# A change to a kernel

A Trainium2 kernel in raw Bass. Each change is traced through the code before it is run; then its result is given, and at the end why.

## The inputs

The reference program's inputs, by name, type and shape:

~~~text
x: float32 [3125, 256]
src: int32 [103125]
dst: int32 [103125]
edge_attr_2: float32 [103125, 2]
edge_type_16: int32 [103125]
L0_gnn_W_forward: float32 [64, 256]
L0_gnn_W_reverse: float32 [64, 256]
L0_gnn_attn_forward: float32 [1, 4, 64]
L1_gnn_W_self: float32 [256, 256]
L1_gnn_W_neigh: float32 [256, 256]
L2_gnn_Wf: float32 [16, 256, 256]
L2_gnn_Wb: float32 [16, 256, 256]
L2_gnn_loop_weight: float32 [256, 256]
L2_gnn_forward_bias: float32 [256]
L2_gnn_backward_bias: float32 [256]
L2_gnn_self_bias: float32 [256]
L3_gnn_W_P_w: float32 [256, 128]
L3_gnn_W_P_b: float32 [128]
L3_gnn_W_pos: float32 [1, 128]
L3_gnn_q1: float32 [128, 128]
L3_gnn_k1: float32 [128, 128]
L3_gnn_v1: float32 [128, 128]
L3_gnn_ln1_s: float32 [128]
L3_gnn_ln1_b: float32 [128]
L3_gnn_q2: float32 [128, 128]
L3_gnn_k2: float32 [128, 128]
L3_gnn_v2: float32 [128, 128]
L3_gnn_ln2_s: float32 [128]
L3_gnn_ln2_b: float32 [128]
L3_gnn_inv_w: float32 [128, 256]
L3_gnn_inv_b: float32 [256]
~~~

## The kernel

This version passes the check below. Parts that the changes do not touch are left out, as marked.

~~~python
import struct
from contextlib import ExitStack
import concourse.bass as bass
from concourse import mybir
def gnn_program(nc, x, src, dst, src_real, etype, attr, wf, wr, wft, wrt, attnt, w_self, w_neigh, rel_f, rel_b, loop_w,
                bias_f, bias_b, bias_self, wp, wp_b, w_pos, q1, k1, v1, ln1_s, ln1_b, q2, k2, v2, ln2_s, ln2_b,
                inv_w, inv_b, out, layers=4):
    f32, i32 = mybir.dt.float32, mybir.dt.int32
    ALU, ACT, AX = mybir.AluOpType, mybir.ActivationFunctionType, mybir.AxisListType
    P = 128
    N, C = 3125, 256
    NP = x.shape[0]
    NB = NP // P
# ... lines 14 to 43 left out
    with ctx:
# ... lines 45 to 49 left out
        def sem(name):
            if name not in sems:
                sems[name] = ctx.enter_context(nc.semaphore(name))
            return sems[name]
        def after(eng, name, value):
            if not (isinstance(value, int) and value <= 0):
                eng.wait_ge(sem(name), value)
# ... lines 57 to 75 left out
        acc = sb("acc", [P, 6600])
# ... lines 77 to 80 left out
        xts = sb("xts", [P, 5, 256])
# ... lines 82 to 84 left out
        ident = sb("ident", [P, P])
# ... lines 86 to 107 left out
        ps = ctx.enter_context(nc.psum_tensor("ps", [P, 8, 512], f32))
# ... lines 109 to 126 left out
        key_i = acc[:, 0:EC].bitcast(i32)
        kb_i = acc[:, EC:2 * EC].bitcast(i32)
        other_i = acc[:, 3 * EC:4 * EC].bitcast(i32)
        etype_i = acc[:, 4 * EC:5 * EC].bitcast(i32)
        prod = acc[:, 5 * EC:6 * EC]
# ... lines 132 to 134 left out
        scratch_gd = [acc[:, i * EC:(i + 1) * EC] for i in (2, 3, 4, 6)]
# ... lines 136 to 164 left out
        tab1 = acc[:, 0:5 * 512]
# ... lines 166 to 189 left out
        decoded.append(xts[:, 1:5, :].rearrange("p a b -> p (a b)")[:, 0:T].bitcast(i32))
# ... lines 191 to 255 left out
        def adder(dve, s, block, n, width, before=None):
            of_tile = tile_blocks(block, n, mybir.EngineType.DVE)
            sums, adds = G // SUMS[s], G // ADDS[s]
            def add(k):
# ... lines 260 to 266 left out
                added = nc.vector.tensor_tensor(acc[:, bass.ds(b * width, width)], acc[:, bass.ds(b * width, width)],
# ... lines 268 to 313 left out
        def dense_act(act, s):
            src_sb, width, _ = DENSE[s]
            def stage_block(it, j):
                nc.scalar.activation(xs[:, j, 0:width], src_sb[:, bass.ds((5 * it + j) * width, width)],
                                     ACT.Copy).then_inc(sem("block_xs"), 1)
            def body(it, more=True):
                for j in range(5):
                    after(act, "block_out", first[s] + 5 * it + j - 4)
                    after(act, "block_tr", first[s] + 5 * it + j + 1)
                    nc.scalar.activation(xts[:, j, 0:width], ps[:, j % 2, 0:width], ACT.Copy)\
# ... lines 324 to 326 left out
                if s == "d0":
                    for j in range(5):
                        after(act, "block_out", first[s] + 5 * it + j + 1)
                        nc.scalar.activation(
                            node_sc[:, bass.ds(5 * it + j, 1), :, :].rearrange("p b w a -> p (b w) a"),
                            ps[:, 2 + j, 0:2 * ROW0].rearrange("p (w c) -> p w c", w=2)[:, :, F0:ROW0], ACT.Copy)\
                            .then_inc(sem("d0_sc"), 1)
                        nc.scalar.activation(tab0[:, bass.ds((5 * it + j) * (2 * ROW0), 2 * ROW0)], ps[:, 2 + j, 0:2 * ROW0],
                                             ACT.Copy).then_inc(sem("block_ev"), 1)
# ... lines 336 to 342 left out
        def dense_pe(pe, s, weights):
            _, width, wide = DENSE[s]
            kin = width // P
            def product(it, j):
                after(pe, "block_xt", first[s] + 5 * it + j + 1)
                after(pe, "block_ev", first[s] + 5 * it + j - 4)
                for k in range(kin):
                    last = nc.tensor.matmul(ps[:, 2 + j, 0:wide], xts[:, j, k * P:(k + 1) * P],
                                            weights[:, k, 0:wide], start=(k == 0), stop=(k == kin - 1))
                last.then_inc(sem("block_out"), 1)
            def body(it):
                for j in range(5):
                    after(pe, "block_xs", first[s] + 5 * it + j + 1)
                    after(pe, "block_xt", first[s] + 5 * it + j - (1 if j else 0))
                    for k in range(kin):
                        last = nc.tensor.transpose(ps[:, j % 2, k * P:(k + 1) * P], xs[:, j, k * P:(k + 1) * P],
                                                   ident[:, :])
# ... lines 360 to 568 left out
        def all_max_dve(dve, name, out, link):
# ... lines 570 to 572 left out
            link(nc.vector.tensor_scalar(small[0:HEADS, 16:16 + HEADS], ident[0:HEADS, 0:HEADS], small[0:HEADS, 8:9], None, ALU.mult))
# ... lines 574 to 576 left out
        def all_max_pe(pe, name):
            pe.wait_ge(sem("all_max"), ALL_MAX[name])
            nc.tensor.transpose(ps[0:HEADS, 7, 0:P], small[:, 0:HEADS], ident[:, :]).then_inc(sem("all_max_rows"), 1)
# ... lines 580 to 584 left out
        def e0_act(act, s):
            def reverse(n, h):
                after(act, of(s, "e0_ms"), n - R + 1)
                after(act, of(s, f"rows_ready{h}"), gathered(s, n, h))
                for k in range(G):
                    last = nc.scalar.activation(lin0[:, h, k, :], rows4[:, h, k, ROW0:2 * ROW0], ACT.Copy,
                                                scale=slots_d[:, bass.ds(n * (G * KD) + (k * KD + 4), 1)])
                last.then_inc(sem(of(s, "e0_reverse")), 1)
            def exponents(n, h):
# ... lines 594 to 598 left out
                for k in range(G):
                    for a in range(HEADS_DVE, HEADS):
                        last = nc.scalar.activation(msgA[:, h, k, a * F0:(a + 1) * F0], ms0[:, h, k, 0:F0], ACT.Copy,
# ... lines 602 to 631 left out
                nc.vector.tensor_tensor(ms0[:, h, :, :], rows4[:, h, :, 0:ROW0], bc(rec[:, :, 3:4], [P, G, ROW0]), ALU.mult)
                add(0)
                after(dve, of(s, "e0_reverse"), n + 1)
                dve.drain()
                nc.vector.tensor_tensor(ms0[:, h, :, :], ms0[:, h, :, :], lin0[:, h, :, :], ALU.add)\
                    .then_inc(sem(of(s, "e0_ms")), 1)
                if s == "e0":
                    nc.vector.tensor_tensor(rec[:, :, 2], rec[:, :, 2], tile_block[:, bass.ds(n * G, G)], ALU.subtract)
                after(dve, of(s, "e0_ms"), n + 1)
                own = ms0[:, h, :, F0:ROW0]
                raw = raw0.rearrange("p (g a) -> p g a", a=HEADS)
                nc.vector.scalar_tensor_tensor(raw, own, 0.2, own, ALU.mult, ALU.max)
                add(1)
                dve.drain()
                nc.vector.tensor_tensor(sc0[:, h, :].rearrange("p (g a) -> p g a", a=HEADS), raw,
                                        bc(shift.unsqueeze(1), [P, G, HEADS]), ALU.subtract).then_inc(sem(of(s, "e0_scores")), 1)
                after(dve, of(s, "group_sum"), n - R + 1)
                places = bc(rec[:, :, 2:3], [P, G, P])
                heres = bc(iota[:, :].unsqueeze(1), [P, G, P])
                nc.vector.tensor_tensor(onehot[:, h, 0:G // 2, :], heres[:, 0:G // 2, :], places[:, 0:G // 2, :], ALU.is_equal)
                add(2)
                nc.vector.tensor_tensor(onehot[:, h, G // 2:G, :], heres[:, G // 2:G, :], places[:, G // 2:G, :], ALU.is_equal)
                if h == R - 1:
                    dve.drain()
                    nc.vector.tensor_tensor(max0[:, :], max0[:, :], sc0.rearrange("p r w -> p (r w)"), ALU.max)
                add(3)
            def finish():
                weighted(NG - 1, (NG - 1) % R)
                add_group(dve, s, block_d, NG - 2, W0D)
                add_group(dve, s, block_d, NG - 1, W0D)
                dve.wait_ge(sem(of(s, "group_added")), NG)
            return step, finish
        CHUNKS = [(0, 2), (2, 5), (5, 10), (10, 15), (15, 20), (20, 25)]
        CHUNK_OF = [c for c, (a, b) in enumerate(CHUNKS) for _ in range(a, b)]
        STARTS = {a: c for c, (a, b) in enumerate(CHUNKS)}
        LASTS = {b - 1: c for c, (a, b) in enumerate(CHUNKS)}
        STRETCH = {"t2": 0, "t3": 1, "t4": 2}
        NORMED = {"t0": 0, "t1": 1, "t2": 2, "t3": 3, "t4": 4, "t5": 0}
        def tr(s, name):
            return ("t5_" if s == "t5" else "t_") + name
        def per_norm(s, value):
            return NB * NORMED[s] + value
        def per_block(s, value):
            return NB * STRETCH[s] + value
        def per_chunk(s, value):
            return len(CHUNKS) * NORMED[s] + value
        def slots_after(lag):
            steps = []
            for m in range(NB):
                steps.append(max(CHUNKS[CHUNK_OF[m]][1] - 1 + lag, steps[-1] + 1 if steps else 0))
            return {step: m for m, step in enumerate(steps)}
        chain = [0]
        def done(ins):
            chain[0] += 1
            ins.then_inc(sem("vector"), 1)
            return chain[0]
        def link(ins):
            nc.vector.wait_ge(sem("vector"), done(ins))
        OUT_BANKS = 6
        def out_bank(m):
            return 2 + m % OUT_BANKS
        def first_norm_dve(dve, o0, den, link):
            for c, (a, b) in enumerate(CHUNKS):
                part, x_part = o0[:, a:b, :], x3[:, a:b, :]
                link(nc.vector.tensor_tensor(part.rearrange("p b (a f) -> p b a f", f=F0), part.rearrange("p b (a f) -> p b a f", f=F0),
                                             bc(den[:, a:b, :].unsqueeze(3), [P, b - a, HEADS, F0]), ALU.mult))
                link(nc.vector.tensor_tensor(x_part, x_part, part, ALU.add))
                stats = [stats_block("t0", m, x_of(m)) for m in range(a, b)]
                if c > 0:
                    scale_chunk(dve, "t0", c - 1)
                for m in range(a, b):
                    mean_block(dve, "t0", m, stats[m - a])
            scale_chunk(dve, "t0", len(CHUNKS) - 1)
        def top_rows_dve(dve):
            ops = [0]
            def step(ins):
                ins.then_inc(sem("d1_top"), 1)
                ops[0] += 1
                return ops[0]
            for i in range(0, NB, 2):
# ... lines 712 to 719 stand in the diff
                    for m in pair:
                        after(dve, "d1_top", last.get(m, 0))
                        dve.nop(nofuse=True)
                        last[m] = step(nc.vector.max(top8[:, m % 2 * 2 + r % 2, :], left[m]))
                    for m in pair:
                        after(dve, "d1_top", last[m])
                        dve.nop(nofuse=True)
                        last[m] = step(nc.vector.match_replace(work[m], top8[:, m % 2 * 2 + r % 2, :], left[m], LOWEST))
                        left[m] = work[m]
                for m in pair:
                    after(dve, "d1_top", last[m])
                    if m // 5 > 1 and m % 5 < 2:
                        after(dve, f"top_stored{m // 5 % 2}", 16 * (m // 10))
                    nc.vector.scalar_tensor_tensor(tab1[:, m % 10 * C:(m % 10 + 1) * C], left[m], LOWEST,
                                                   ps[:, out_bank(m), C:2 * C], ALU.is_equal, ALU.mult).then_inc(sem("block_ev"), 1)
        def top_rows_act(act):
            def turned(m):
# ... lines 737 to 742 stand in the diff
                for m in range(a, b):
# ... lines 744 to 751 stand in the diff
                after(pe, "d1_xt", m - 1)
                for k in range(2):
                    last = nc.tensor.transpose(ps[:, m % 2, k * P:(k + 1) * P], x_of(m)[:, k * P:(k + 1) * P], ident[:, :])
                last.then_inc(sem("d1_turned"), 1)
            def product(m):
                after(pe, "d1_xt", m + 1)
                if m >= OUT_BANKS:
# ... lines 759 to 765 stand in the diff
                    turn(m)
                if m > 0:
                    product(m - 1)
        SLOT2, SLOT3 = slots_after(3), slots_after(2)
        STEPS2, STEPS3 = max(SLOT2) + 4, max(SLOT3) + 4
        def moments_in(store):
            return (store[:, 0:NB * 6].rearrange("p (b w) -> p b w", w=6), store[:, NB * 6:NB * 8].rearrange("p (b w) -> p b w", w=2),
                    store[:, NB * 8:NB * 9], store[:, NB * 9:NB * 10], store[:, NB * 10:NB * 11])
        MOMENTS = {"t0": moments_in(moments), "t1": moments_in(moments), "t2": moments_in(moments), "t3": moments_in(moments), "t4": moments_in(moments), "t5": moments_in(big1)}
        def stats_block(s, m, src):
            stat6, _, _, _, _ = MOMENTS[s]
            return done(nc.vector.bn_stats(stat6[:, m, :], src))
        def mean_block(dve, s, m, stats):
            stat6, mean_var, _, _, _ = MOMENTS[s]
            after(dve, "vector", stats)
            nc.vector.bn_aggr(mean_var[:, m, :], stat6[:, m, :]).then_inc(sem(tr(s, "mean")), 1)
        def root_chunk(act, s, c, eps):
            a, b = CHUNKS[c]
            _, mean_var, std, _, _ = MOMENTS[s]
            after(act, tr(s, "mean"), per_norm(s, b))
            nc.scalar.activation(std[:, a:b], mean_var[:, a:b, 1], ACT.Sqrt, bias=eps).then_inc(sem(tr(s, "root")), 1)
        def scale_chunk(dve, s, c):
            a, b = CHUNKS[c]
            _, mean_var, std, rstd, shifted = MOMENTS[s]
            after(dve, tr(s, "root"), per_chunk(s, c + 1))
            link(nc.vector.reciprocal(rstd[:, a:b], std[:, a:b]))
            nc.vector.scalar_tensor_tensor(shifted[:, a:b], mean_var[:, a:b, 0], -1.0, rstd[:, a:b], ALU.mult, ALU.mult)\
                .then_inc(sem(tr(s, "scale")), 1)
        def norm_block(act, s, m, dst, src):
            _, _, _, rstd, shifted = MOMENTS[s]
            after(act, tr(s, "scale"), per_chunk(s, CHUNK_OF[m] + 1))
            nc.scalar.activation(dst, src, ACT.Identity, bias=shifted[:, m:m + 1], scale=rstd[:, m:m + 1])\
                .then_inc(sem(tr(s, "normed")), 1)
        def x_of(m):
            return x_sb[:, m * C:(m + 1) * C]
        def emb_of(m):
            return emb[:, m * D:(m + 1) * D]
        def kv_of(m):
            return big1[:, m * 2 * D:(m + 1) * 2 * D]
        def q_of(m):
            return q_sb[:, m * D:(m + 1) * D]
        def xt_of(m, k):
            return xts[:, m % 5, k * P:(k + 1) * P]
        def embt_of(m):
            return xs[:, m % 5, 0:P]
        XT_BANK, ET_BANK, Q_BANK, KV_BANK, Y_BANK = [0, 1], [2, 3], [4, 5], [6, 7], [2, 3, 4, 5]
        def kv_act(act, s, m):
            after(act, tr(s, "kv"), per_block(s, m + 1))
            nc.scalar.activation(kv_of(m), ps[:, KV_BANK[m % 2], 0:2 * D], ACT.Copy).then_inc(sem(tr(s, "tabled")), 1)
        def project_pe(pe, s, m, weights):
            after(pe, tr(s, "embt"), per_block(s, m + 1))
            after(pe, tr(s, "q_out"), per_block(s, m - 1))
            nc.tensor.matmul(ps[:, Q_BANK[m % 2], 0:D], embt_of(m), weights[:, 0:D], start=True, stop=True)\
                .then_inc(sem(tr(s, "q")), 1)
            after(pe, tr(s, "tabled"), per_block(s, m - 1))
            nc.tensor.matmul(ps[:, KV_BANK[m % 2], 0:2 * D], embt_of(m), weights[:, D:3 * D], start=True, stop=True)\
                .then_inc(sem(tr(s, "kv")), 1)
        def clear_sums(pool, ready):
            pool.wait_ge(sem(ready), NB)
            pool.memset(acc[:, 0:NB * W3], 0.0).then_inc(sem("acc_zero"), 1)
        UNITS = [tuple(range(m, min(m + 2, NB))) for m in range(0, NB, 2)]
        UNIT_AT = {step: UNITS[m // 2] for step, m in SLOT2.items() if m in (UNITS[m // 2][-1],)}
        TURN_BANK = [5, 6, 7]
        def project_out(dve, q, m, s):
            g = m // 5
            slot = (s * (NB // 5) + g) % 2
            after(dve, "pf_mm", NB * q + m + 1)
            if m % 5 == 0:
                if isinstance(q, int):
                    after(dve, f"pf_stored{slot}", 32 * ((q * (NB // 5) + g) // 2))
                else:
                    after(dve, f"pf_stored{slot}", (q - s) * (16 * (NB // 5)) + 32 * ((s * (NB // 5) + g) // 2))
            nc.vector.tensor_tensor(
                projtab[:, slot, m % 5, :].rearrange("p (r c) -> p r c", r=2),
                ps[:, m % 5, :].rearrange("p (r c) -> p r c", r=2),
                bc(bias[:, 1, :].unsqueeze(1), [P, 2, C]), ALU.add).then_inc(sem("pf_ev"), 1)
        def project_in(pe, q, m, s):
            after(pe, "pf_ev", NB * q + m - 4)
            for k in range(2):
                last = nc.tensor.matmul(ps[:, m % 5, :], xt_all[:, k, m * P:(m + 1) * P], wring[:, s, k, :],
                                        start=(k == 0), stop=(k == 1))
            last.then_inc(sem("pf_mm"), 1)
        def relate_dve(dve):
            a1 = acc[:, 0:NB * C].rearrange("p (b w) -> p b w", w=C)
# ... lines 850 to 853 left out
            for s in range(STEPS2):
                if s < NB:
                    nc.vector.scalar_tensor_tensor(x_of(s), a1[:, s, 0:C], share[:, s:s + 1], x_of(s), ALU.mult, ALU.add)\
                        .then_inc(sem("t1_x"), 1)
                if 0 <= s - 1 < NB:
                    after(dve, "t1_x", s)
                    stats[s - 1] = stats_block("t1", s - 1, x_of(s - 1))
# ... lines 861 to 866 left out
        def relate_act(act):
            def turned(u):
                after(act, "xt_turned", u[-1] + 1)
                nc.scalar.activation(xt_all[:, :, u[0] * P:(u[-1] + 1) * P].rearrange("p k (i n) -> p i k n", n=P),
                                     ps[:, TURN_BANK[u[0] // 2 % 3], 0:len(u) * C].rearrange("p (i k n) -> p i k n", k=2, n=P),
                                     ACT.Copy).then_inc(sem("xt_all"), len(u))
            for s in range(STEPS2):
                if s - 2 in LASTS:
                    root_chunk(act, "t1", LASTS[s - 2], EPS5)
                if s in SLOT2:
                    norm_block(act, "t1", SLOT2[s], x_of(SLOT2[s]), x_of(SLOT2[s]))
                if s - 1 in UNIT_AT:
                    turned(UNIT_AT[s - 1])
        def relate_pe(pe):
            def turn(m):
                after(pe, tr("t1", "normed"), per_norm("t1", m + 1))
                after(pe, "xt_all", m // 2 * 2 - 4)
                for k in range(2):
                    last = nc.tensor.transpose(ps[:, TURN_BANK[m // 2 % 3], (m % 2 * 2 + k) * P:(m % 2 * 2 + k + 1) * P],
                                               x_of(m)[:, k * P:(k + 1) * P], ident[:, :])
# ... lines 887 to 896 left out
        def self_pe(pe, m):
            bank = SELF_BANK
            after(pe, "self_out", m)
            nc.tensor.matmul(ps[:, bank, 0:C], ident[:, :], x_of(m), start=True, stop=False)
# ... lines 901 to 903 left out
        def self_act(act, m):
            after(act, "self_mm", m + 1)
            nc.scalar.activation(x_of(m), ps[:, SELF_BANK, 0:C], ACT.Copy).then_inc(sem("self_out"), 1)
# ... lines 907 to 917 left out
        def enter_dve(dve):
            a2 = acc[:, 0:NB * (C + 1)].rearrange("p (b w) -> p b w", w=C + 1)
# ... lines 920 to 932 left out
            for s in range(STEPS2):
                if s < NB:
                    nc.vector.scalar_tensor_tensor(x_of(s), a2[:, s, 0:C], share[:, s:s + 1], x_of(s), ALU.mult, ALU.add)\
                        .then_inc(sem("t2_x"), 1)
                if 0 <= s - 1 < NB:
                    after(dve, "t2_x", s)
                    stats[s - 1] = stats_block("t2", s - 1, x_of(s - 1))
# ... lines 940 to 947 left out
        def enter_act(act):
            def turned(m):
                after(act, tr("t2", "x_t"), per_block("t2", m + 1))
                after(act, "t2_p", m - 4)
                nc.scalar.activation(xts[:, m % 5, :], ps[:, XT_BANK[m % 2], 0:C], ACT.Copy).then_inc(sem("t2_xt"), 1)
# ... lines 953 to 957 left out
            for s in range(STEPS2):
                if s - 2 in LASTS:
                    root_chunk(act, "t2", LASTS[s - 2], EPS5)
                if s in SLOT2:
                    norm_block(act, "t2", SLOT2[s], x_of(SLOT2[s]), x_of(SLOT2[s]))
# ... lines 963 to 968 left out
        def enter_pe(pe):
            def turn(m):
                after(pe, tr("t2", "normed"), per_norm("t2", m + 1))
                after(pe, "t2_xt", m - 1)
                for k in range(2):
                    last = nc.tensor.transpose(ps[:, XT_BANK[m % 2], k * P:(k + 1) * P], x_of(m)[:, k * P:(k + 1) * P], ident[:, :])
# ... lines 975 to 981 left out
            def project(m):
                after(pe, tr("t2", "embt"), per_block("t2", m + 1))
                after(pe, tr("t2", "q_out"), per_block("t2", m - 1))
                nc.tensor.transpose(ps[:, Q_BANK[m % 2], 0:D], embt_of(m), ident[:, :])
# ... lines 986 to 997 left out
        a3 = acc[:, 0:NB * W3].rearrange("p (b w) -> p b w", w=W3)
# ... lines 999 to 1054 left out
        def turn_emb(pe, s, m):
            after(pe, tr(s, "normed"), per_norm(s, m + 1))
            after(pe, tr(s, "embt"), per_block(s, m - 1))
            nc.tensor.transpose(ps[:, XT_BANK[m % 2], 0:P], emb_of(m), ident[:, :]).then_inc(sem(tr(s, "x_t")), 1)
# ... lines 1059 to 1066 left out
        def leave_dve(dve):
            s = "t4"
            stats, shares = {}, {0: shares_chunk(dve, 0)}
            for n in range(LAST_STEPS):
# ... lines 1071 to 1081 left out
                if n - 3 in SLOT3:
                    after(dve, "t5_x", SLOT3[n - 3] + 1)
                    stats["x", SLOT3[n - 3]] = stats_block("t5", SLOT3[n - 3], x_of(SLOT3[n - 3]))
# ... lines 1085 to 1088 left out
        def leave_act(act):
# ... lines 1090 to 1095 left out
            def summed(m):
                after(act, "t5_y", m + 1)
                nc.scalar.activation(x_of(m), ps[:, Y_BANK[m % 4], 0:C], ACT.Copy).then_inc(sem("t5_x"), 1)
# ... lines 1099 to 1103 left out
            for n in range(LAST_STEPS):
# ... lines 1105 to 1114 left out
                if n in done:
                    norm_block(act, "t5", done[n], x_of(done[n]), x_of(done[n]))
        def leave_pe(pe):
            def result(m):
                after(pe, tr("t4", "embt"), per_block("t4", m + 1))
                after(pe, "t5_x", m - 3)
                nc.tensor.matmul(ps[:, Y_BANK[m % 4], 0:C], ident[:, :], x_of(m), start=True, stop=False)
# ... lines 1122 to 1137 left out
        def att_act(act, s):
            start = NG * ATTENTIONS.index(s)
            def transposed(n, h):
                after(act, "att_tr", start + n + 1)
                nc.scalar.activation(oneT[:, h, :, :], ps[:, h % 2, :].rearrange("p (g e) -> p g e", g=G), ACT.Copy)\
# ... lines 1143 to 1155 left out
        def att_pe(pe, s):
            start = NG * ATTENTIONS.index(s)
            def transposes(n, h):
                after(pe, "tile_onehot", onehots0[s] + n + 1)
                after(pe, "att_oneT", start + n - 1)
                for k in range(G):
                    last = nc.tensor.transpose(ps[:, h % 2, k * P:(k + 1) * P], onehot[:, h, k, :], ident[:, :])
# ... lines 1163 to 1367 left out
        def _(pool):
            pool.iota(iota_i[:, :], [[1, P]], base=0, channel_multiplier=0).then_inc(sem("iota"), 1)
            pool.iota(iota_t_i, [[1, T]], base=0, channel_multiplier=0).then_inc(sem("iota"), 1)
            pool.memset(ident[:, :], 0.0).then_inc(sem("consts"), 1)
# ... lines 1372 to 1375 left out
            pool.affine_select(out=ident[:, :], in_=ident[:, :], compare_op=ALU.not_equal, fill=1.0, base=0,
# ... lines 1377 to 1424 left out
        def _(act):
            act.wait_ge(sem("w0_scores"), 1)
            for k in range(2):
                nc.scalar.activation(wring[:, 0, k, F0:ROW0], ps[:, 2, k * HEADS:(k + 1) * HEADS], ACT.Copy)
                last = nc.scalar.activation(wring[:, 0, k, ROW0 + F0:2 * ROW0], ps[:, 2, (2 + k) * HEADS:(3 + k) * HEADS], ACT.Copy)
# ... lines 1430 to 1441 left out
            if layers > 2:
                relate_act(act)
                def pb_xt(m, q):
                    if q == PAIRS // 2:
                        after(act, "pb_mm", m * PAIRS)
                        nc.scalar.activation(xts[:, 0, :].rearrange("p (k n) -> p k n", k=2), xt_all[:, :, bass.ds(m * P, P)],
                                             ACT.Copy).then_inc(sem("pb_xt"), 1)
                groups_beside(act, lambda n, h: None, pb_xt)
                act.wait_ge(sem("loop_loaded"), 16 * 3)
                nc.scalar.activation(w_loop, w_loop, ACT.Copy, scale=2.0).then_inc(sem("loop_twice"), 1)
# ... lines 1452 to 1462 left out
        def _(dve):
# ... lines 1464 to 1480 left out
            link(nc.vector.tensor_reduce(falls[:, 0:1], prod[:, 0:EC - 1], AX.X, ALU.max))
            link(nc.vector.tensor_tensor(falls[:, 0:1], falls[:, 0:1], falls[:, 1:2], ALU.add))
            for b in range(BINS):
                count_bin(dve, b)
            dve.wait_ge(sem("gd_count"), BINS)
            dve.wait_ge(sem("gs_filled"), 16)
            link(nc.vector.tensor_copy(iota_t, iota_t_i))
            sort_tiles(dve, link)
            both = attr_sb.rearrange("p (f w) -> p w f", w=2)
            link(nc.vector.tensor_reduce(small[:, 0:2], both, AX.X, ALU.max))
            link(nc.vector.tensor_reduce(small[:, 2:4], both, AX.X, ALU.min))
            dve.sem_inc(sem("attr_ranged"), 1)
            dve.wait_ge(sem("sort_blocks"), 1)
            link(nc.vector.tensor_copy(unsorted[:, 0:1], ps[0:1, 0, FALLS:FALLS + 1]))
            link(nc.vector.tensor_scalar(in_order[:, 0:1], ps[0:1, 0, FALLS:FALLS + 1], 0.0, None, ALU.is_equal))
            first_f = rows[0:1, :, :].rearrange("p a b -> p (a b)")[:, 2 * EC:2 * EC + T]
            for half in range(2):
                link(nc.vector.tensor_scalar(first_f[:, half * (T // 2):(half + 1) * (T // 2)], ps[0:1, 6 + half, 0:T // 2],
                                             float(-OFF), in_order[:, 0:1], ALU.add, ALU.mult))
            link(nc.vector.scalar_tensor_tensor(first_f, iota_t[0:1, :], float(P), first_f, ALU.mult, ALU.add))
            link(nc.vector.tensor_scalar(tile_first, first_f, float(OFF), None, ALU.add))
            dve.sem_inc(sem("gd_known"), 1)
            blocks_of_tiles(dve, link)
            ranking = nc.vector.value_load(unsorted[0:1, 0:1])
            with dve.If(ranking != 0):
                with dve.Fori(0, BINS) as b:
                    rank_bin(dve, b, sem("gd_rank"))
                nc.vector.tensor_copy(row_d, scratch_gd[3]).then_inc(sem("gd_rows"), 1)
                dve.wait_ge(sem("gd_rows"), 1)
            link(nc.vector.tensor_scalar(small[:, 2:4], small[:, 2:4], -1.0, None, ALU.mult))
            all_max_dve(dve, "ranges", ranges, link)
            link(nc.vector.tensor_scalar(low, ranges, -1.0, None, ALU.mult))
            dve.wait_ge(sem("gd_recorded"), 16)
            dve.wait_ge(sem("gd_scattered"), 1)
            dve.wait_ge(sem("d0_sc"), NB)
            part = [small[:, 32 + 100 * w:32 + 100 * w + NB * HEADS].rearrange("p (b a) -> p b a", a=HEADS) for w in range(2)]
            for w in range(2):
                f_or_r = node_sc[:, :, w, :]
                link(nc.vector.tensor_scalar(part[w], f_or_r, ranges[:, w:w + 1], None, ALU.mult))
                link(nc.vector.scalar_tensor_tensor(part[w], f_or_r, low[:, 2 + w:3 + w], part[w], ALU.mult, ALU.max))
            link(nc.vector.tensor_tensor(part[0], part[0], part[1], ALU.add))
            link(nc.vector.tensor_reduce(small[:, 0:HEADS], part[0].rearrange("p b a -> p a b"), AX.X, ALU.max))
            link(nc.vector.scalar_tensor_tensor(small[:, 0:HEADS], small[:, 0:HEADS], 0.2, small[:, 0:HEADS], ALU.mult, ALU.max))
            all_max_dve(dve, "bound", shift, link)
            link(nc.vector.memset(max0[:, :], LOWEST))
            link(nc.vector.memset(acc[:, :], 0.0))
            dve.wait_ge(sem("table_stored"), TABLE_STORED["d0"])
            link(nc.vector.memset(msgA[:, :, :, W0:W0D], 1.0))
            step, finish = e0_dve(dve, "e0")
            groups(dve, step)
            finish()
            link(nc.vector.tensor_reduce(small[:, 0:HEADS], max0[:, :].rearrange("p (g a) -> p a g", a=HEADS), AX.X, ALU.max))
            all_max_dve(dve, "top", under, link)
            link(nc.vector.tensor_reduce(small[:, 8:9], under, AX.X, ALU.min))
            link(nc.vector.tensor_scalar(again[0:1, 0:1], small[0:1, 8:9], -FAR, None, ALU.is_lt))
            dve.sem_inc(sem("e0_known"), 1)
            once_more = nc.vector.value_load(again[0:1, 0:1])
            with dve.If(once_more != 0):
                nc.vector.memset(acc[:, :], 0.0).then_inc(sem("again_ready"), 1)
                nc.vector.tensor_tensor(shift, shift, under, ALU.add).then_inc(sem("again_ready"), 1)
                dve.wait_ge(sem("again_ready"), 2)
                nc.vector.memset(under, 0.0).then_inc(sem("again_ready"), 1)
                dve.wait_ge(sem("again_ready"), 3)
                step, finish = e0_dve(dve, AGAIN)
                groups(dve, step)
                finish()
            dve.sem_inc(sem("e0_under"), 1)
            dve.sem_inc(sem("e0_done"), 1)
            a0 = acc[:, 0:NB * W0D].rearrange("p (b w) -> p b w", w=W0D)
            den = small[:, 128:128 + NB * HEADS].rearrange("p (b a) -> p b a", a=HEADS)
            dve.wait_ge(sem("e0_eps"), 1)
            link(nc.vector.tensor_scalar(eps0, eps0, 1e-10, None, ALU.mult))
            link(nc.vector.tensor_tensor(den, a0[:, :, HEADS * F0:W0], bc(eps0.unsqueeze(1), [P, NB, HEADS]), ALU.add))
            link(nc.vector.reciprocal(den, den))
            o0 = a0[:, :, 0:HEADS * F0]
            first_norm_dve(dve, o0, den, link)
            deg = small[:, 128:128 + NB]
            link(nc.vector.tensor_copy(deg.unsqueeze(2), a0[:, :, W0:W0D]))
            if layers > 1:
                top_rows_dve(dve)
# ... lines 1561 to 1569 stand in the diff
                def group(n, h, begin=plain, end=plain):
                    next_one_hot(dve, "e1", slots_d, KD, n + AHEAD)
                    add = adder(dve, "e1", block_d, n, C)
                    begin(n)
                    for k in range(G - 1):
                        add(k)
                    end(n)
                    add(G - 1)
                for n in range(AHEAD):
                    next_one_hot(dve, "e1", slots_d, KD, n)
                for n in range(R):
                    group(n, n)
                for i in range(SORT_IT):
                    for h in range(R):
                        if h < 3:
                            group(i * R + (R + h), h, lambda n: top_of(dve, h), lambda n: less_top(dve, h))
                        else:
                            group(i * R + (R + h), h)
                            dve.drain()
                            nc.vector.tensor_copy(kept[:, bass.ds(i * 24, 24)].rearrange("p (r w) -> p r w", r=3), top8[:, 0:3, :])
                n = R * (SORT_IT + 1)
                dve.drain()
                group(n, n % R)
                pure_chunks(dve, link)
                group(n + 1, (n + 1) % R)
                mixed_chunks(dve, link)
                n += 2
                for k in range(NSG // 8):
                    group(n, n % R, lambda n: top_of(dve, 0), lambda n: less_top(dve, 0))
                    nc.vector.tensor_copy(singles[:, k * 8:k * 8 + 8], top8[:, 0, :])
                    n += 1
                dve.drain()
                while n + 2 < COUNTED:
                    group(n, n % R)
                    n += 1
                group(n, n % R)
                single_bins(dve, link)
                group(n + 1, (n + 1) % R)
                count_codes(dve, bin_c, eq_c, cnt_c, NCH, link)
                group(n + 2, (n + 2) % R)
                count_codes(dve, bin_s, eq_s, cnt_s, NSG, link)
                link(nc.vector.scalar_tensor_tensor(cnt[:, 0:NB], cnt_c[:, 0:NB], float(CHUNK), cnt_s[:, 0:NB], ALU.mult, ALU.add))
                dve.sem_inc(sem("sort_counted"), 1)
                assert n + 2 == COUNTED
                for m in range(COUNTED + 1, COUNTED + 4):
                    group(m, m % R)
                code_tables(dve, link)
                group(COUNTED + 4, (COUNTED + 4) % R)
                group(COUNTED + 5, (COUNTED + 5) % R)
                dve.wait_ge(sem("sort_tends"), 2)
                link(nc.vector.tensor_tensor(tend[0:NB, 1:2], tend[0:NB, 0:1], ps[0:NB, 6, 0:1], ALU.add))
                nc.vector.tensor_scalar(ge_s[0:NB - 1, :], iota_t[0:NB - 1, :], tend[0:NB - 1, 1:2], None, ALU.is_ge)\
                    .then_inc(sem("sort_ge"), 1)
                group(COUNTED + 6, (COUNTED + 6) % R)
                dve.wait_ge(sem("gs_trash"), 2)
                code_rows(dve, bin_c, eq_c, tab_c, upto, look_c, pos_c, junk_c, to_c, NCH, link)
                dve.sem_inc(sem("gs_rows"), 1)
                group(COUNTED + 7, (COUNTED + 7) % R)
                code_rows(dve, bin_s, eq_s, tab_s, iota[:, 0:NSG], look_s, pos_s, junk_s, to_s, NSG, link)
                dve.sem_inc(sem("gs_rows"), 1)
                group(COUNTED + 8, (COUNTED + 8) % R)
                dve.wait_ge(sem("sort_blocks"), 3)
                for half in range(2):
                    link(nc.vector.tensor_copy(block_s[0:1, half * (T // 2):(half + 1) * (T // 2)], ps[0:1, 6 + half, 0:T // 2]))
                rest = -(-(COUNTED + 9) // R)
                for m in range(COUNTED + 9, rest * R):
                    group(m, m % R)
                for i in range(rest, NG // R):
                    for h in range(R):
                        group(i * R + h, h)
                dve.wait_ge(sem("group_added"), adds0["e1"] + NG)
            def mean_add(a, dg):
                link(nc.vector.tensor_scalar(small[:, 160:160 + NB], dg, 1.0, None, ALU.max))
                link(nc.vector.reciprocal(small[:, 160:160 + NB], small[:, 160:160 + NB]))
                link(nc.vector.tensor_tensor(a, a, bc(small[:, 160:160 + NB].unsqueeze(2), [P, NB, C]), ALU.mult))
                link(nc.vector.tensor_tensor(x3, x3, a, ALU.add))
            if layers > 2:
                dve.wait_ge(sem("pf_bias"), 16)
                relate_dve(dve)
                def pairs(q, s):
# ... lines 1650 to 1656 left out
                link(nc.vector.memset(acc[:, :], 0.0))
# ... lines 1658 to 1686 left out
                mean_add(acc[:, 0:NB * C].rearrange("p (b w) -> p b w", w=C), deg)
                link(nc.vector.memset(acc[:, :], 0.0))
# ... lines 1689 to 1707 left out
        def _(pe):
# ... lines 1709 to 1754 left out
            if layers > 2:
# ... lines 1756 to 1766 left out
                for k in range(-(-T // P)):
                    wide = min(P, T - k * P)
                    last = nc.tensor.transpose(ps[:, 5 + k // 4, k % 4 * P:k % 4 * P + wide], codes_t[0:wide, k, :],
                                               ident[0:wide, 0:wide])
                last.then_inc(sem("codes_turned"), 1)
                def pb(m, q):
# ... lines 1773 to 1779 left out
                    for k in range(2):
                        last = nc.tensor.matmul(ps[:, 4 + q % 4, :], xts[:, 0, k * P:(k + 1) * P], rel_res[2 * q + k],
# ... lines 1782 to 1838 left out
~~~

## The check

Each version is built for the chip and then run in the instruction-level simulator with its race detector on. The run must end, and the outputs must be finite and agree with the reference within bounds. A version can fail by a data race, a semaphore race, a deadlock, NaN or inf, wrong values, a read of memory that it has not written, or a refusal by the build. The simulator fills memory that was never written with NaN and refuses most reads of bytes that still belong to an earlier tile.

## Change 1, to the kernel above

~~~diff
--- before.py
+++ after.py
@@ -712,8 +712,7 @@
                 pair = range(i, min(i + 2, NB))
                 left, last = {}, {}
                 for m in pair:
-                    after(dve, "d1_out", m + 1)
-                    nc.vector.tensor_tensor(x_of(m), x_of(m), ps[:, out_bank(m), 0:C], ALU.add)
+                    after(dve, "d1_kept", m + 1)
                     left[m] = ps[:, out_bank(m), C:2 * C]
                 for r in range(MAXK // 8):
                     work = {m: msg[:, (m % 2 * 2 + r % 2) * C:(m % 2 * 2 + r % 2 + 1) * C] for m in pair}
@@ -737,6 +736,9 @@
                 after(act, "d1_turned", m + 1)
                 after(act, "d1_out", m - 4)
                 nc.scalar.activation(xts[:, m % 5, :], ps[:, m % 2, 0:C], ACT.Copy).then_inc(sem("d1_xt"), 1)
+            def kept_x(m):
+                after(act, "d1_out", m + 1)
+                nc.scalar.activation(x_of(m), ps[:, out_bank(m), 0:C], ACT.Copy).then_inc(sem("d1_kept"), 1)
             ahead = {1: (0, 1), 2: (2, 3), 3: (4,)}
             for c, (a, b) in enumerate(CHUNKS):
                 root_chunk(act, "t0", c, EPS5)
@@ -744,8 +746,13 @@
                     norm_block(act, "t0", m, x_of(m), x_of(m))
                 for m in ahead.get(c, ()):
                     turned(m)
+                if c == 4:
+                    kept_x(0)
             for m in range(5, NB):
                 turned(m)
+                kept_x(m - 4)
+            for m in range(NB - 4, NB):
+                kept_x(m)
         def top_rows_pe(pe):
             def turn(m):
                 after(pe, tr("t0", "normed"), per_norm("t0", m + 1))
@@ -759,7 +766,10 @@
                     after(pe, "block_ev", first["d1"] + m - OUT_BANKS + 1)
                 for k in range(2):
                     last = nc.tensor.matmul(ps[:, out_bank(m), :], xts[:, m % 5, k * P:(k + 1) * P], wring[:, 0, k, :],
-                                            start=(k == 0), stop=(k == 1))
+                                            start=(k == 0), stop=False)
+                for k in range(2):
+                    last = nc.tensor.matmul(ps[:, out_bank(m), k * P:(k + 1) * P], xts[:, m % 5, k * P:(k + 1) * P], ident[:, :],
+                                            start=False, stop=(k == 1))
                 last.then_inc(sem("d1_out"), 1)
             for m in range(NB + 1):
                 if m < NB:
@@ -1561,9 +1571,10 @@
                 dve.wait_ge(sem("block_ev"), first["d1"] + NB)
                 nc.vector.memset(rows[:, :, C:C + 1], 1.0).then_inc(sem("ones_col"), 1)
                 link(nc.vector.tensor_copy(here_sum, iota[:, :]))
+                link(nc.vector.memset(acc[:, 10 * C:6600], 0.0))
                 for h in range(2):
                     dve.wait_ge(sem(f"top_stored{h}"), TOP_STORED[h])
-                link(nc.vector.memset(acc[:, :], 0.0))
+                link(nc.vector.memset(acc[:, 0:10 * C], 0.0))
                 pack_codes(dve, link)
                 def plain(n):
                     return None
~~~

### Trace

1. The hunks, in order.
 - `top_rows_dve`: drops the `d1_out` wait and the add of `ps[:, out_bank(m), 0:C]` into `x_of(m)`, and waits `d1_kept` at m+1.
 - `top_rows_act`: adds `kept_x(m)`, which waits `d1_out` at m+1, copies `ps[:, out_bank(m), 0:C]` to `x_of(m)` and increments `d1_kept`.
 - Scheduling on ACT: `kept_x(0)` at c == 4, `kept_x(m - 4)` after each `turned(m)`, and four calls at the end.
 - `product` on PE: the two wide matmuls lose their stop flag; two matmuls of `xts` against `ident` follow on columns 0:128 and 128:256, and `d1_out` moves to the last of them.
 - The clear of `acc`: split at column 10 * C = 2560, the upper part placed before the `top_stored` waits.

2. Does the identity product give x in the right columns? `turn(m)` writes the transpose of feature block k to `ps[:, m % 2, k * P:(k + 1) * P]`, and ACT copies it to `xts[:, m % 5, :]`. So `xts[:, m % 5, k * P:(k + 1) * P]` is [feature, node]. A matmul computes lhsT.T @ rhs, so against `ident` it gives [node, feature of block k]. It lands in columns k*128 to k*128+127. With the wide product that makes x + x·W, which is what the removed add produced. All operands are 128 by 128 in SBUF, the output is 128 columns in one bank, and `ident` already serves as an operand of `turn`.

3. Do the written-bits allow the addition? For each m, matmul k=0 has `start=True` over 512 columns. It clears the bank's bits in all four quadrants, then sets every column. The k=1 matmul adds. The identity matmuls have `start=False` and find their bits set, so they add. No other start falls in that bank between them, since `turn` uses banks 0 and 1. Only columns 128:256 see a stop flag. The Trainium skill's PSUM page says `last_mm` has no observable effect on hardware and that hardware allows a synchronised read of a partial sum, so on a chip columns 256:512 read correctly.

4. Is `d1_out` still a completion signal for all four matmuls? `last` is rebound in the second loop, so the increment sits on the fourth. The TensorE page states that matmuls complete in program order. At count m+1 all of block m has landed. `turned(m)` waits `d1_out` at m-4 before overwriting slot m % 5: at m=5 that is 1, so `product(0)`, identity reads included, is over; at m=24 it is 20, so `product(19)` is over. The new reads of `xts` are covered.

5. Can `kept_x(m)` overwrite x while PE or ACT still uses it? It waits `d1_out` m+1. `product(m)` waited `d1_xt` m+1, and `turned(m)` waited `d1_turned` m+1, set by the last transpose of x_of(m). That transpose waited for `normed` m+1. Both the norm's write and the transpose's reads precede the copy. The DVE statistics of `t0` precede the norm through mean, root and scale.

6. Bank sharing between ACT and DVE: ACT reads columns 0:256 of bank 2 + m % 6, while DVE reads columns 256:512 of the same bank. Disjoint columns would still collide. DVE waits `d1_kept` m+1 for both members of the pair before its first `max`, so ACT's read of each bank has finished. While DVE works on pair (0, 1) in banks 2 and 3, ACT may copy blocks 2 to 4 in banks 4 to 6. Block 6 returns to bank 2, but `product(6)` waits `block_ev` at first + 1, set by block 0's `scalar_tensor_tensor`. So neither PE's write nor ACT's later read meets DVE. For `product(24)` in bank 2 the wait is first + 19, so block 18 is done. ACT's earlier read is ordered before PE's write through `d1_kept` then `block_ev`.

7. Does the ACT order count every block once? `kept_x(0)` runs at c=4; m=5 gives block 1, m=6 gives 2, m=24 gives 20; the tail gives 21, 22, 23, 24. That is 25 increments in ascending order, so count m+1 names block m. Only ACT increments `d1_kept` in the printed lines.

8. Deadlock, first part: `kept_x(0)` waits for `product(0)`. PE issues turn(0), turn(1), product(0). These need `normed` 2 and `d1_xt` 1; ACT norms 0 and 1 in chunk 0 and runs `turned(0)` in chunk 1, both before c=4. `product(0)` has no `block_ev` wait. ACT then continues to root chunk 5; the DVE's mean for it does not wait on `d1_kept`.

9. Deadlock, middle: at m=14 ACT waits `d1_turned` 15. PE reaches turn(14) after product(12), which needs block 6 finished on DVE. The pair (6, 7) needs `d1_kept` 8; ACT has copied blocks 0 to 9 by then, a count of 10. `kept_x(10)` then needs product(10), already issued ahead of turn(14). Progress holds.

10. Deadlock, end: at m=24 turn(24) follows product(22), which needs block 16; pair (16, 17) needs count 18, and ACT has 20 (blocks 0 to 19). In the tail, `kept_x(24)` needs product(24), hence block 18; pair (18, 19) needs count 20, present. The stores add a second question: could ACT's tail now wait on a store it never waited on before? Block 18 needs only the `top_stored1` wait of m=15 and 16, value 16; block 16, already needed by the old `turned(24)`, needed the same store. The wait at m=20 for value 32 comes later than block 18. No new edge to the stores appears.

11. DVE neighbours after the add is removed: the first `max` reads PSUM directly after the waits. `match_replace` waits for its own `max` through `d1_top`. Its write of `msg` slot r=0 follows the previous pair's final read on the in-order DVE queue, with a completed `max` between. The removed add read and wrote only x and PSUM and carried no increment, so it ordered nothing for `msg`, `top8` or `tab1`. Later DVE reads of x, such as `relate_dve`, follow the waits up to `d1_kept` 25. `block_ev` for each block also follows its copy, so consumers gated on it see x.

12. The split clear: `tab1` is `acc[:, 0:5 * 512]`, columns 0 to 2559, and the top rows go to `m % 10 * C`, at most 2560. The early memset covers 2560 to 6599, outside anything the stores of `tab1` read. Its earlier contents, `a0`, were read by linked DVE operations ending with the copy to `deg`. The lower part is still cleared after both `top_stored` waits. The two memsets cover the full 6600 columns. The issuers of the stores are in left-out lines, though the table they store is `tab1`.

13. Weighing: the arithmetic, written-bits, buffer reuse and progress all close. The riskiest access is ACT's read of `ps[:, out_bank(m), 0:C]` beside DVE's reads of the same bank, closed by `after(dve, "d1_kept", m + 1)`, with PE's reuse closed by its `block_ev` wait. What remains is left-out code around the clear and the semaphore budget. The forecast is a pass.

Verdict before the run: it passes the check (chance of passing: 87 in 100).

### Result

The version passed the check.

## Why change 1 passed

A near version failed with a data race:

~~~text
PsumBankConflict: PSUM bank conflict (core 0): DVE READ(ps) and the earlier Activation READ(ps) both use PSUM bank 3, partitions 0-31, and nothing orders them: the earlier instruction is Activation instruction #2848 and engine DVE is only synchronized with Activation instructions through #2841.
Prior Instruction I-38674 : ACT Activation wait:S[d1_out]>=2 out=[dt.float32@x_sb_set+256:[[6400, 128], [1, 256]]] in=[dt.float32@ps_set+1536:[[4096, 128], [1, 256]], 0, 1, 0] func=ActivationFunctionType.Copy  update:S[d1_kept]++1
Current Instruction I-66249 : DVE Max out=[dt.float32@top8_set+16:[[32, 128], [1, 8]]] in=[dt.float32@ps_set+1792:[[4096, 128], [1, 256]]]  update:S[d1_top]++1
~~~

From that version to this one:

~~~diff
--- before.py
+++ after.py
@@ -713,5 +713,5 @@
                 left, last = {}, {}
                 for m in pair:
-                    after(dve, "d1_out", m + 1)
+                    after(dve, "d1_kept", m + 1)
                     left[m] = ps[:, out_bank(m), C:2 * C]
                 for r in range(MAXK // 8):
~~~

The easiest place to break is the bank that ACT and DVE now both read. `kept_x(m)` copies `ps[:, out_bank(m), 0:C]`, while the `max` reads `ps[:, out_bank(m), C:2 * C]`: different columns, same bank. The deciding rule is on the skill's PSUM page and in the message: two engines on one bank and quadrant conflict, read against read included, even at disjoint columns.

`after(dve, "d1_kept", m + 1)` keeps this version right. `d1_kept` is raised by the copy itself, so the first `max` of a pair starts after both copies.

The near version waits on `d1_out`, the same event that releases ACT. Its message shows this for block 1: the Activation waits `S[d1_out]>=2` and reads from `ps_set+1536`, which is 3 * 512. The Max reads from `ps_set+1792`, 256 columns further in bank 3. DVE was synchronized only through Activation instruction #2841, and the copy is #2848.

In the kernel before the change DVE itself did the add from columns 0:C, so no ACT read of these banks existed here.

Reuse of a bank is held by `after(pe, "block_ev", first["d1"] + m - OUT_BANKS + 1)`: `product(6)` needs block 0 finished, and that block's DVE work came after its copy.

On a chip. No chip run of this version is shown, and a pass in the simulator leaves that open.

The trace in hindsight. The forecast was right. Step 6 decided it: it put ACT's read and DVE's read in one bank, said disjoint columns would still collide, and closed it with the `d1_kept` wait; the near version fails on that pair.

Step 10 is false in "Block 18 needs only the `top_stored1` wait of m=15 and 16": blocks 10 and 11 also wait `top_stored0` at 16, earlier on the same queue. Its conclusion stands, since block 16 is behind those waits too.

The other counts recompute. The doubt in step 12 about who issues the stores rested on left-out lines; the pass shows no race there in the simulator.

To carry over. When part of a PSUM bank's evacuation moves to another engine, check that the engine reading the other columns waits on the first reader's own completion, not on the matmul's semaphore that releases both.
